# A change to a kernel

A Trainium2 kernel in raw Bass for eight cores. Each change is traced through the code before it is run; then its result is given, and at the end why.

## The inputs

From the reference program:

~~~python
kernel_name = 'mk_metaformer_d1_conv_nchw512_r2_3c65c9'
~~~

The reference program's inputs, by name, type and shape, before any split over the cores:

~~~text
x: float32 [8, 256, 32, 32]
L0_conv_wq: float32 [256, 256]
L0_conv_bq: float32 [256]
L0_conv_wk: float32 [256, 256]
L0_conv_bk: float32 [256]
L0_conv_wv: float32 [256, 256]
L0_conv_bv: float32 [256]
L0_conv_wo: float32 [256, 256]
L0_conv_bo: float32 [256]
L0_ffn_W_gate: float32 [256, 8]
L0_ffn_b_gate: float32 [8]
L0_ffn_W_thr: float32 [256, 1]
L0_ffn_b_thr: float32 [1]
L0_ffn_W_exp: float32 [8, 256, 256]
L0_ffn_b_exp: float32 [8, 256]
~~~

## The kernel

This version passes the check below. Parts that the changes do not touch are left out, as marked.

~~~python
from contextlib import ExitStack
import concourse.bass as bass
import concourse.mybir as mybir
from concourse.alu_op_type import AluOpType as ALU
F32 = mybir.dt.float32
F32R = mybir.dt.float32r
ACT = mybir.ActivationFunctionType
AX = mybir.AxisListType
CORES = 8
P = 128
C, SIDE = 256, 32
L = SIDE * SIDE
K2 = C // P
TILES = L // P
PAIRS = TILES // 2
HEADS, HD = 8, 32
E = 8
EPS_ATT = 1e-6
EPS_LN1 = 1e-6
EPS_LN2 = 1e-5
THRESHOLD = 0.25
NO_WEIGHT = 1e-30
GC = 10
WC = GC + E * C
CM = C + 2
STACK = 96
ROWS = E + 1
ACCS = 5
EXPERT_BANKS = 3
WARM_UP = 5
BRIDGE = 1
GATE_OPS = 8
GROUPS = [slice(0, GC + 2 * C)] + [slice(GC + 2 * g * C, GC + 2 * (g + 1) * C) for g in (1, 2, 3)]
PIECES = [(0, 0), (1, 0), (0, 1), (1, 1), (0, 2), (1, 2), (0, 3), (1, 3)]
DVE_PIECES = (0, 1, 2, 3, 4)
def need(engine, semaphore, count):
    if count > 0:
        engine.wait_ge(semaphore, count)
def real(t):
    return 0 <= t < TILES
def pair(p):
    return slice(2 * p, 2 * p + 2)
def half(i):
    return slice(i * P, (i + 1) * P)
def build(nc, x_cm, x_tm, wk, wq, wv, wo, b_kq, b_gate, b_value, w_gated, b_exp, out):
    ctx = ExitStack()
    with ctx:
        def sb(name, shape, dt=F32):
            return ctx.enter_context(nc.sbuf_tensor(name, shape, dt))
        def bank(name):
            return ctx.enter_context(nc.psum_tensor(name, [P, 512], F32))
        def sem(name):
            return ctx.enter_context(nc.semaphore(name))
        def f32(ap):
            return ap.bitcast(F32)
        ident = sb("ident", [P, P])
        ones = sb("ones", [P, P])
        mask = sb("mask", [P, K2, P])
        zeros = sb("zeros", [P, E])
# ... lines 60 to 79 left out
        be = sb("be", [STACK, C], F32R)
        x_in = sb("x_in", [P, PAIRS, K2, 2 * P])
        x_tok = sb("x_tok", [P, TILES, C])
        x_res = sb("x_res", [P, TILES, C])
        sums1 = sb("sums1", [P, TILES, 6])
        stats1 = sb("stats1", [P, TILES, 2])
        var1 = sb("var1", [P, TILES])
        rstd1 = sb("rstd1", [P, TILES])
        shift1 = sb("shift1", [P, TILES])
        mean1 = sb("mean1", [P, TILES])
        n1 = sb("n1", [P, TILES, C])
        k_e = sb("k_e", [P, TILES, C])
        k_o = sb("k_o", [P, TILES, C])
        k_acc = sb("k_acc", [P, 2, C])
        k_fold = sb("k_fold", [P, C])
        k_sum = sb("k_sum", [P, C])
        xk = sb("xk", [P, K2 * C])
        kv = sb("kv", [P, K2, P])
        mix = sb("mix", [P, K2, CM])
        q_t = sb("q_t", [P, TILES, C])
        q_e = sb("q_e", [P, TILES, C])
        q_o = sb("q_o", [P, TILES, C])
        q_dot = sb("q_dot", [P, 2, 2, C])
        den = sb("den", [P, TILES, HEADS])
        den_e = sb("den_e", [P, TILES, HEADS])
        z = sb("z", [P, TILES, HEADS])
        qz = sb("qz", [P, 2, 2, C])
        q_turn = sb("q_turn", [P, 2, 2, K2, P])
        x2 = sb("x2", [P, 4, C])
        square = sb("square", [P, C])
        power = sb("power", [P, 4])
        var2 = sb("var2", [P, 4])
        rstd2 = sb("rstd2", [P, 4])
        n2_hi = sb("n2_hi", [P, 2, K2, P], F32R)
        n2_lo = sb("n2_lo", [P, 2, K2, P], F32R)
        logit = sb("logit", [P, 2, E + 1])
        neg_max = sb("neg_max", [P, 2])
        thr_exp = sb("thr_exp", [P, 2])
# ... lines 118 to 124 left out
        w_stack = sb("w_stack", [P, 2, STACK], F32R)
        w_turn = sb("w_turn", [STACK, 2, P], F32R)
        acc = sb("acc", [P, 2, C])
        acc_last = sb("acc_last", [P, 2, C])
        scaled = sb("scaled", [P, 2, 2, C])
        scaled7 = sb("scaled7", [P, 2, C])
        b_term = sb("b_term", [P, 2, C])
        pair_sum = sb("pair_sum", [P, C])
        bias_sum = sb("bias_sum", [P, C])
        triple = sb("triple", [P, C])
        y = sb("y", [P, TILES, C])
        banks = [bank(f"bank{i}") for i in range(8)]
        k_banks = q_banks = banks[0:4]
        expert_banks = banks[0:EXPERT_BANKS]
        p_be = banks[3]
        turn_banks = banks[4:6]
        p_o, p_tq = banks[4], banks[5]
        p_xk, p_kv = banks[6], banks[7]
        mix_banks = (p_xk, p_kv)
        p_tn, p_g = banks[6], banks[7]
        G_EXP = GC + C + 2
        g_exp = p_g[:, G_EXP:G_EXP + E]
        g_sum = p_g[:, G_EXP + E:G_EXP + E + 1]
        chosen = p_g[:, G_EXP + 2 * E:G_EXP + 3 * E]
        w_sum = p_g[:, G_EXP + 3 * E:G_EXP + 3 * E + 1]
        def expert_bank(t, n):
            return expert_banks[(4 * t + n) % EXPERT_BANKS]
        def expert_columns(t, e):
            return expert_bank(t, (e - 1) // 2)[:, (e - 1) % 2 * C:((e - 1) % 2 + 1) * C]
        ld_w = [sem("ld_wk"), sem("ld_wq")]
        ld_wv, ld_wo, ld_bkq, ld_bog, ld_bv, ld_be = (
            sem(n) for n in ("ld_wv", "ld_wo", "ld_bkq", "ld_bog", "ld_bv", "ld_be"))
        ld_e = [sem(f"ld_e{g}") for g in range(len(GROUPS))]
        cm_loaded = [sem(f"cm_loaded{p}") for p in range(PAIRS)]
        tm_loaded = [sem(f"tm_loaded{p}") for p in range(PAIRS)]
        y_stored = sem("y_stored")
        const_set, ones_set = sem("const_set"), sem("ones_set")
        w_mean_done, w_set_in = sem("w_mean_done"), sem("w_set_in")
        wo_mean, wo_set, bo_mean_set = sem("wo_mean"), sem("wo_set"), sem("bo_mean_set")
# ... lines 164 to 169 left out
        keys_added, k_acc_step, k_fold_set = sem("keys_added"), sem("k_acc_step"), sem("k_fold_set")
        ksum_done, k_sum_set, xk_set, kv_done = sem("ksum_done"), sem("k_sum_set"), sem("xk_set"), sem("kv_done")
        kv_set, mix_done, mix_set = sem("kv_set"), sem("mix_done"), sem("mix_set")
        q_projected, q_t_set, q_exp_set, q_set = sem("q_projected"), sem("q_t_set"), sem("q_exp_set"), sem("q_set")
        q_dot_dve, q_dot_gp, den_set, den_e_set, z_set = (
            sem("q_dot_dve"), sem("q_dot_gp"), sem("den_set"), sem("den_e_set"), sem("z_set"))
# ... lines 176 to 186 left out
        CONSTS = 8 + P // HD
        def flat(ap):
            return ap.rearrange("p k l -> p (k l)")
        def heads(ap):
            return ap.rearrange("p t (h d) -> p (t h) d", h=HEADS)
        block = ctx.enter_context(nc.Block())
        @block.sync
        def _(sp):
            def load_image(p):
                sp.dma_start(x_in[:, p].rearrange("p k l -> p (k l)"), x_cm[p]).then_inc(cm_loaded[p], 16)
            def load_tokens(p):
                sp.dma_start(x_tok[:, pair(p)].rearrange("p t c -> p (t c)"), x_tm[p]).then_inc(tm_loaded[p], 16)
            def load_experts(g):
                at = GROUPS[g]
                width = at.stop - at.start
                sp.dma_start(we_raw[:, :, at], w_gated[:, 2 * at.start:2 * at.stop].rearrange("p (k c) -> p k c", c=width)
                             ).then_inc(ld_e[g], 16)
            def load_projection(n, m):
                sp.dma_start(wkq_t[:, n], m).then_inc(ld_w[n], 16)
# ... lines 206 to 231 left out
        def _(gp):
# ... lines 233 to 243 left out
            for h in range(P // HD):
                at = slice(h * HD, (h + 1) * HD)
                gp.memset(mask[at, :, at], 1.0).then_inc(const_set, 1)
            gp.wait_ge(const_set, CONSTS)
            def scale_input(p):
                gp.wait_ge(stats1_set, 2 * p + 2)
                gp.tensor_scalar(var1[:, pair(p)], stats1[:, pair(p), 1], EPS_LN1, 1.0, ALU.add, ALU.mult).then_inc(var1_set, 1)
                gp.wait_ge(var1_set, p + 1)
                gp.tensor_tensor(rstd1[:, pair(p)], var1[:, pair(p)], neg_half[:, 0:2], ALU.pow).then_inc(rstd1_set, 1)
                gp.wait_ge(rstd1_set, p + 1)
                for t in (2 * p, 2 * p + 1):
                    gp.tensor_scalar(shift1[:, t:t + 1], stats1[:, t, 0:1], rstd1[:, t:t + 1], -1.0,
                                     ALU.mult, ALU.mult).then_inc(shift1_set, 1)
            def add_up_keys(p):
                gp.wait_ge(k_set, p + 1)
                if p > 1:
                    gp.wait_ge(k_acc_step, p - 1)
                gp.tensor_tensor(k_acc[:, :], k_o[:, pair(0)] if p == 1 else k_acc[:, :], k_o[:, pair(p)],
                                 ALU.add).then_inc(k_acc_step, 1)
            def fold_keys():
                gp.wait_ge(k_acc_step, PAIRS - 1)
                gp.tensor_tensor(k_fold[:, :], k_acc[:, 0], k_acc[:, 1], ALU.add).then_inc(k_fold_set, 1)
            def add_bias(p):
                if p == 0:
                    gp.wait_ge(ld_bog, 16)
                gp.wait_ge(tm_loaded[p], 16)
                gp.tensor_tensor(x_res[:, pair(p)], x_tok[:, pair(p)], b_o.unsqueeze(1).to_broadcast([P, 2, C]),
                                 ALU.add).then_inc(x_res_set, 1)
            def experts_low(n):
                k, cols = PIECES[n][0], GROUPS[PIECES[n][1]]
                gp.wait_ge(we_hi_set, n + 1)
                gp.tensor_tensor(we_lo[:, k, cols], we_raw[:, k, cols], f32(we_hi[:, k, cols]),
                                 ALU.subtract).then_inc(we_lo_gp, 1)
            def dot_queries(p):
                gp.wait_ge(k_sum_set, 1)
                gp.wait_ge(q_set, p + 1)
                need(gp, den_set, p - 1)
                gp.tensor_tensor(q_dot[:, p % 2], q_o[:, pair(p)], k_sum[:, :].unsqueeze(1).to_broadcast([P, 2, C]),
                                 ALU.mult).then_inc(q_dot_gp, 1)
            def scale_queries(p):
                gp.wait_ge(z_set, p + 1)
                need(gp, q_turned, p - 1)
                gp.tensor_tensor(heads(qz[:, p % 2]), heads(q_o[:, pair(p)]),
                                 z[:, pair(p)].rearrange("p t h -> p (t h)").unsqueeze(2).to_broadcast([P, 2 * HEADS, HD]),
                                 ALU.mult).then_inc(qz_gp, 1)
            def scale_tokens(t):
                i = t % 4
                gp.wait_ge(power_set, t + 1)
                need(gp, w_scale_set, t - 3)
                gp.tensor_scalar(var2[:, i:i + 1], power[:, i:i + 1], 1.0 / C, EPS_LN2, ALU.mult, ALU.add).then_inc(rstd2_step, 1)
                gp.wait_ge(rstd2_step, 2 * t + 1)
                gp.tensor_tensor(rstd2[:, i:i + 1], var2[:, i:i + 1], neg_half[:, 0:1], ALU.pow).then_inc(rstd2_step, 1)
            def stack_weights(t):
                i, row = t % 2, w_row[:, t % 4]
                gp.wait_ge(w_set, t + 1)
                need(gp, w_turned, t - 1)
                gp.tensor_copy(w_stack[:, i, 0:ROWS], row).then_inc(w_stack_step, 1)
                gp.tensor_copy(w_stack[:, i, 64:64 + ROWS], row).then_inc(w_stack_step, 1)
                gp.wait_ge(w_stack_step, 3 * t + 1)
                gp.tensor_tensor(w_stack[:, i, 32:32 + ROWS], row, f32(w_stack[:, i, 0:ROWS]),
                                 ALU.subtract).then_inc(w_stack_step, 1)
            def add_pair(t):
                gp.wait_ge(scaled_set, 2 * t + 2)
                need(gp, bias_sum_set, t)
                gp.tensor_tensor(pair_sum[:, :], scaled[:, t % 2, 0], scaled[:, t % 2, 1], ALU.add).then_inc(pair_set, 1)
            def add_seventh(t):
                gp.wait_ge(scaled7_set, t + 1)
                gp.wait_ge(pair_set, t + 1)
                need(gp, triple_set, t)
                gp.tensor_tensor(bias_sum[:, :], pair_sum[:, :], scaled7[:, t % 2], ALU.add).then_inc(bias_sum_set, 1)
            def add_biases(t):
                gp.wait_ge(b_term_set, t + 1)
                gp.wait_ge(bias_sum_set, t + 1)
                need(gp, y_set, t)
                gp.tensor_tensor(triple[:, :], bias_sum[:, :], b_term[:, t % 2], ALU.add).then_inc(triple_set, 1)
            def finish(t):
                gp.wait_ge(acc_step, ACCS * (t + 1))
                gp.wait_ge(triple_set, t + 1)
                gp.tensor_tensor(y[:, t], acc[:, t % 2], triple[:, :], ALU.add).then_inc(y_set, 1)
            def step(s):
                if s > 0:
                    if real(s + 1):
                        scale_tokens(s + 1)
                    add_seventh(s - 1)
                stack_weights(s)
                if s == 1:
                    scale_queries(2)
                    dot_queries(3)
                if s == 3:
                    scale_queries(3)
                if s > 0:
                    add_biases(s - 1)
                    finish(s - 1)
                if s == 0:
                    add_bias(3)
                if s < TILES - 1:
                    add_pair(s)
            scale_input(0)
            scale_input(1)
            scale_input(2)
            scale_input(3)
            add_up_keys(1)
            add_up_keys(2)
            add_up_keys(3)
            fold_keys()
            add_bias(0)
            experts_low(5)
            experts_low(6)
            experts_low(7)
            dot_queries(1)
            add_bias(1)
            scale_queries(1)
            scale_tokens(0)
            scale_tokens(1)
            add_bias(2)
            dot_queries(2)
            for s in range(TILES):
                step(s)
        @block.scalar
        def _(act):
            act.dma_start(b_v[:, :], b_value).then_inc(ld_bv, 16)
            def biases_in(n):
                act.wait_ge(ld_bkq, 16)
                at = slice(n * C, (n + 1) * C)
                act.activation(b_kq1[:, at], b_raw[:, at], ACT.Identity, bias=1.0).then_inc(bias_set, 1)
            def output_weights():
                act.wait_ge(ld_wo, 16)
                act.wait_ge(const_set, CONSTS)
                for k in range(K2):
                    act.activation(wo_c[:, k, 0:C], wo_raw[:, k], ACT.Copy, scale=-1.0 / C,
                                   accum_out=wo_c[:, k, C:C + 1]).then_inc(wo_mean, 1)
                for k in range(K2):
                    act.wait_ge(wo_mean, k + 1)
                    act.activation(wo_c[:, k, 0:C], wo_raw[:, k], ACT.Identity, bias=wo_c[:, k, C:C + 1]).then_inc(wo_set, 1)
            def output_bias():
                act.wait_ge(ld_bog, 16)
                act.activation(bo_copy[:, :], b_o, ACT.Copy, scale=1.0 / C, accum_out=bo_mean[:, :]).then_inc(bo_mean_set, 1)
            def biases_high():
                act.wait_ge(ld_be, 16)
                act.activation(be_top[:, :], be_raw[:, :], ACT.Copy).then_inc(be_hi_set, 1)
                act.activation(be[0:64, :], be_raw[0:64, :], ACT.Copy).then_inc(be_hi_set, 1)
            def experts_high(n):
                k, g = PIECES[n]
                act.wait_ge(ld_e[g], 16)
                act.activation(we_hi[:, k, GROUPS[g]], we_raw[:, k, GROUPS[g]], ACT.Copy).then_inc(we_hi_set, 1)
            def normalise(p):
                act.wait_ge(shift1_set, 2 * p + 2)
                for t in (2 * p, 2 * p + 1):
                    act.activation(n1[:, t], x_tok[:, t], ACT.Identity, bias=shift1[:, t:t + 1],
                                   scale=rstd1[:, t:t + 1]).then_inc(n1_set, 1)
            def keys_exp(p):
                if p == 0:
                    act.wait_ge(const_set, CONSTS)
                act.wait_ge(k_t_set, 2 * p + 2)
                act.activation(flat(k_e[:, pair(p)]), k_banks[p][:, :], ACT.Exp, bias=neg_one[:, :]).then_inc(k_exp_set, 1)
            def queries_exp(p):
                act.wait_ge(q_t_set, 2 * p + 2)
                act.activation(flat(q_e[:, pair(p)]), q_banks[p][:, :] if p < 2 else flat(q_t[:, pair(p)]), ACT.Exp,
                               bias=neg_one[:, :]).then_inc(q_exp_set, 1)
            def key_sums_out():
                act.wait_ge(ksum_done, 1)
                act.activation(k_sum[:, :], p_tq[:, 0:C], ACT.Copy).then_inc(k_sum_set, 1)
            def products_out():
                act.wait_ge(keys_added, PAIRS)
                act.activation(xk[:, :], p_xk[:, :], ACT.Copy).then_inc(xk_set, 1)
            def mix_out():
                for d in range(K2):
                    act.wait_ge(mix_done, d + 1)
                    act.activation(mix[:, d], mix_banks[d][:, 0:CM], ACT.Copy).then_inc(mix_set, 1)
            def queries_out(p):
                act.wait_ge(q_turned, p + 1)
                need(act, attended, 2 * (p - 1))
                act.activation(q_turn[:, p % 2].rearrange("p t k l -> p (t k l)"), p_tq[:, :], ACT.Copy).then_inc(q_turn_set, 1)
            def token_power(t):
                i = t % 4
                act.wait_ge(x2_set, 2 * t + 1)
                need(act, rstd2_step, 2 * (t - 4) + 1)
                act.activation(square[:, :], x2[:, i], ACT.Square, accum_out=power[:, i:i + 1]).then_inc(power_set, 1)
            def tokens_high(t):
                act.wait_ge(n_turned, t + 1)
                need(act, experts_done, 4 * (t - 1))
                act.activation(flat(n2_hi[:, t % 2]), p_tn[:, 0:C], ACT.Copy).then_inc(n2_hi_set, 1)
            def gate_exp(t):
                i = t % 2
                act.wait_ge(gate_step, GATE_OPS * t + 1)
                act.activation(thr_exp[:, i:i + 1], logit[:, i, E:E + 1], ACT.Exp, scale=-1.0).then_inc(thr_exp_set, 1)
                act.wait_ge(gate_step, GATE_OPS * t + 2)
                act.activation(g_exp, logit[:, i, 0:E], ACT.Exp, bias=neg_max[:, i:i + 1],
                               accum_out=g_sum).then_inc(g_exp_set, 1)
            def scale_pair(t):
                i = t % 2
                act.wait_ge(experts_done, 4 * t + 2)
                act.wait_ge(w_scale_set, t + 1)
                need(act, pair_set, t - 1)
                act.activation(scaled[:, i, 0], expert_columns(t, 3), ACT.Copy, scale=w_scale[:, i, 3:4]).then_inc(scaled_set, 1)
                act.activation(scaled[:, i, 1], expert_columns(t, 4), ACT.Copy, scale=w_scale[:, i, 4:5]).then_inc(scaled_set, 1)
            def scale_seventh(t):
                i = t % 2
                act.wait_ge(experts_done, 4 * t + 4)
                need(act, bias_sum_set, t - 1)
                act.activation(scaled7[:, i], expert_columns(t, 7), ACT.Copy, scale=w_scale[:, i, 7:8]).then_inc(scaled7_set, 1)
            def weights_out(t):
                act.wait_ge(w_turned, t + 1)
                need(act, be_done, t - 1)
                to_turn = p_tq if t == TILES - 1 else p_be
                act.activation(w_turn[:, t % 2], to_turn[0:STACK, 0:P], ACT.Copy).then_inc(w_turn_set, 1)
            def bias_out(t):
                act.wait_ge(be_done, t + 1)
                need(act, triple_set, t - 1)
                act.activation(b_term[:, t % 2], p_be[:, 0:C], ACT.Copy).then_inc(b_term_set, 1)
            def step(s):
                gate_exp(s)
                if s > 0:
                    scale_seventh(s - 1)
                if real(s + 1):
                    tokens_high(s + 1)
                if s % 2 == 0 and real(s + 2):
                    queries_out(s // 2 + 1)
                if s < TILES - 1:
                    scale_pair(s)
                if s > 0:
                    bias_out(s - 1)
                if real(s + 2):
                    token_power(s + 2)
                weights_out(s)
            biases_in(0)
            keys_exp(0)
            normalise(0)
            biases_in(1)
            normalise(1)
            keys_exp(1)
            normalise(2)
            keys_exp(2)
            experts_high(0)
            normalise(3)
            keys_exp(3)
            experts_high(1)
            experts_high(2)
            output_bias()
            queries_exp(0)
            output_weights()
            experts_high(3)
            key_sums_out()
            products_out()
            experts_high(4)
            experts_high(5)
            experts_high(6)
            queries_exp(1)
            experts_high(7)
            biases_high()
            queries_out(0)
            mix_out()
            queries_exp(2)
            token_power(0)
            tokens_high(0)
            token_power(1)
            queries_exp(3)
            for s in range(TILES):
                step(s)
        @block.vector
        def _(dve):
            def weights_in(n):
                dve.wait_ge(w_mean_done, n + 1)
                for k in range(K2):
                    dve.tensor_tensor(kq_w[n][:, k], turn_banks[n][:, 0:C], wkq_t[:, n, k], ALU.add).then_inc(w_set_in, 1)
            def biases_low():
                dve.wait_ge(be_hi_set, 1)
                dve.tensor_tensor(be[64:STACK, :], be_raw[64:STACK, :], f32(be_top[64:STACK, :]),
                                  ALU.subtract).then_inc(be_set, 1)
            def experts_low(n):
                k, cols = PIECES[n][0], GROUPS[PIECES[n][1]]
                dve.wait_ge(we_hi_set, n + 1)
                dve.tensor_tensor(we_lo[:, k, cols], we_raw[:, k, cols], f32(we_hi[:, k, cols]),
                                  ALU.subtract).then_inc(we_lo_dve, 1)
            def input_stats(p):
                dve.wait_ge(tm_loaded[p], 16)
                for t in (2 * p, 2 * p + 1):
                    dve.bn_stats(sums1[:, t], x_tok[:, t]).then_inc(sums1_set, 1)
                for t in (2 * p, 2 * p + 1):
                    dve.wait_ge(sums1_set, t + 1)
                    dve.bn_aggr(stats1[:, t], sums1[:, t]).then_inc(stats1_set, 1)
            def input_means():
                dve.wait_ge(bo_mean_set, 1)
                dve.wait_ge(stats1_set, TILES)
                dve.tensor_scalar(mean1[:, :], stats1[:, :, 0], bo_mean[:, :], None, ALU.add).then_inc(mean1_set, 1)
            def keys_out(p):
                if p == 0:
                    dve.wait_ge(bias_set, 1)
                dve.wait_ge(k_projected, 2 * p + 2)
                dve.wait_ge(rstd1_set, p + 1)
                for i in range(2):
                    t, at = 2 * p + i, slice(i * C, (i + 1) * C)
                    dve.scalar_tensor_tensor(k_banks[p][:, at], k_banks[p][:, at], rstd1[:, t:t + 1], b_kq1[:, 0:C],
                                             ALU.mult, ALU.add).then_inc(k_t_set, 1)
            def keys_map(p):
                dve.wait_ge(k_exp_set, p + 1)
                dve.scalar_tensor_tensor(flat(k_o[:, pair(p)]), flat(k_e[:, pair(p)]), 1.0, k_banks[p][:, :],
                                         ALU.min, ALU.max).then_inc(k_set, 1)
            def queries_in(p):
                if p == 0:
                    dve.wait_ge(bias_set, 2)
                dve.wait_ge(q_projected, 2 * p + 2)
                for i in range(2):
                    t, at = 2 * p + i, slice(i * C, (i + 1) * C)
                    dve.scalar_tensor_tensor(q_banks[p][:, at] if p < 2 else q_t[:, t], q_banks[p][:, at], rstd1[:, t:t + 1],
                                             b_kq1[:, C:2 * C], ALU.mult, ALU.add).then_inc(q_t_set, 1)
            def queries_map(p):
                dve.wait_ge(q_exp_set, p + 1)
                dve.scalar_tensor_tensor(flat(q_o[:, pair(p)]), flat(q_e[:, pair(p)]), 1.0,
                                         q_banks[p][:, :] if p < 2 else flat(q_t[:, pair(p)]),
                                         ALU.min, ALU.max).then_inc(q_set, 1)
            def dot_queries(p):
                dve.wait_ge(k_sum_set, 1)
                dve.wait_ge(q_set, p + 1)
                dve.tensor_tensor(q_dot[:, p % 2], q_o[:, pair(p)], k_sum[:, :].unsqueeze(1).to_broadcast([P, 2, C]),
                                  ALU.mult).then_inc(q_dot_dve, 1)
            def denominator_sums(p):
                if p == 0:
                    dve.wait_ge(q_dot_dve, 1)
                else:
                    dve.wait_ge(q_dot_gp, p)
                dve.tensor_reduce(den[:, pair(p)].rearrange("p t h -> p (t h)"), heads(q_dot[:, p % 2]), AX.X,
                                  ALU.add).then_inc(den_set, 1)
            def invert_denominators(p):
                dve.wait_ge(den_set, p + 1)
                dve.tensor_scalar(den_e[:, pair(p)], den[:, pair(p)], EPS_ATT, None, ALU.add).then_inc(den_e_set, 1)
                dve.wait_ge(den_e_set, p + 1)
                dve.reciprocal(z[:, pair(p)], den_e[:, pair(p)]).then_inc(z_set, 1)
            def scale_queries(p):
                dve.wait_ge(z_set, p + 1)
                dve.tensor_tensor(heads(qz[:, p % 2]), heads(q_o[:, pair(p)]),
                                  z[:, pair(p)].rearrange("p t h -> p (t h)").unsqueeze(2).to_broadcast([P, 2 * HEADS, HD]),
                                  ALU.mult).then_inc(qz_dve, 1)
            def mask_kv():
                dve.wait_ge(kv_done, 1)
                dve.wait_ge(const_set, CONSTS)
                dve.tensor_tensor(flat(kv[:, :, :]), p_kv[:, 0:C], flat(mask[:, :, :]), ALU.mult).then_inc(kv_set, 1)
            def residual(t):
                dve.wait_ge(attended, t + 1)
                dve.wait_ge(x_res_set, t // 2 + 1)
                if t == 0:
                    dve.wait_ge(mean1_set, 1)
                need(dve, n_turned, t - 3)
                need(dve, w_stack_step, 3 * (t - 3))
                need(dve, power_set, t - 3)
                dve.scalar_tensor_tensor(x2[:, t % 4], p_o[:, 0:C], mean1[:, t:t + 1], x_res[:, t],
                                         ALU.subtract, ALU.add).then_inc(x2_set, 1)
                dve.tensor_tensor(w_row[:, t % 4, E:ROWS], mean1[:, t:t + 1], p_o[:, C:C + 1], ALU.subtract).then_inc(x2_set, 1)
            def tokens_low(t):
                dve.wait_ge(n2_hi_set, t + 1)
                dve.tensor_tensor(flat(n2_lo[:, t % 2]), p_tn[:, 0:C], f32(flat(n2_hi[:, t % 2])),
                                  ALU.subtract).then_inc(n2_lo_set, 1)
            def gate_logits(t):
                i = t % 2
                if t == 0:
                    dve.wait_ge(ld_bog, 16)
                dve.wait_ge(gated, t + 1)
                dve.wait_ge(rstd2_step, 2 * t + 2)
                dve.scalar_tensor_tensor(logit[:, i], p_g[:, 0:E + 1], rstd2[:, t % 4:t % 4 + 1], b_g,
                                         ALU.mult, ALU.add).then_inc(gate_step, 1)
                dve.wait_ge(gate_step, GATE_OPS * t + 1)
                dve.tensor_reduce(neg_max[:, i:i + 1], logit[:, i, 0:E], AX.X, ALU.max, negate=True).then_inc(gate_step, 1)
            def gate_choice(t):
                i = t % 2
                at = slice(i, i + 1)
                dve.wait_ge(thr_exp_set, t + 1)
                dve.tensor_scalar(thr_den[:, at], thr_exp[:, at], 1.0, 1.0 / THRESHOLD, ALU.add, ALU.mult).then_inc(gate_step, 1)
                dve.wait_ge(gate_step, GATE_OPS * t + 3)
                dve.reciprocal(thr_inv[:, at], thr_den[:, at]).then_inc(gate_step, 1)
                dve.wait_ge(gate_step, GATE_OPS * t + 4)
                dve.wait_ge(g_exp_set, t + 1)
                dve.tensor_tensor(cut[:, at], g_sum, thr_inv[:, at], ALU.mult).then_inc(gate_step, 1)
                dve.wait_ge(gate_step, GATE_OPS * t + 5)
                dve.scalar_tensor_tensor(chosen, g_exp, cut[:, at], zeros[:, :], ALU.subtract, ALU.max,
                                         accum_out=w_sum).then_inc(gate_step, 1)
                dve.wait_ge(gate_step, GATE_OPS * t + 6)
                dve.tensor_scalar(w_top[:, at], w_sum, NO_WEIGHT, None, ALU.max).then_inc(gate_step, 1)
                dve.wait_ge(gate_step, GATE_OPS * t + 7)
                dve.reciprocal(w_inv[:, at], w_top[:, at]).then_inc(gate_step, 1)
                dve.wait_ge(gate_step, GATE_OPS * t + 8)
                need(dve, scaled7_set, t - 1)
                dve.tensor_scalar(w_scale[:, i], chosen, w_inv[:, at], rstd2[:, t % 4:t % 4 + 1],
                                  ALU.mult, ALU.mult).then_inc(w_scale_set, 1)
                dve.tensor_scalar(w_row[:, t % 4, 0:E], chosen, w_inv[:, at], None, ALU.mult).then_inc(w_set, 1)
            def add(t, e, base=None):
                i = t % 2
                psum = p_g[:, GC:GC + C]
                if e:
                    psum = expert_columns(t, e)
                    dve.wait_ge(acc_step, ACCS * t + (e if e < 3 else e - 2))
                    dve.wait_ge(experts_done, 4 * t + (e - 1) // 2 + 1)
                else:
                    dve.wait_ge(w_scale_set, t + 1)
                    need(dve, y_set, t - 1)
                dve.scalar_tensor_tensor(acc[:, i], psum, w_scale[:, i, e:e + 1], acc[:, i] if base is None else base,
                                         ALU.mult, ALU.add).then_inc(acc_step, 1)
            def step(s):
                gate_choice(s)
                add(s, 0, x2[:, s % 4])
                if s > 0:
                    add(s, 1)
                if real(s + 1):
                    tokens_low(s + 1)
                if s == 0:
                    add(s, 1)
                add(s, 2)
                if s == 0:
                    queries_map(3)
                add(s, 5)
                if s == 0:
                    denominator_sums(2)
                    invert_denominators(2)
                if s == 2:
                    denominator_sums(3)
                    invert_denominators(3)
                if real(s + 2):
                    residual(s + 2)
                if real(s + 1):
                    gate_logits(s + 1)
                add(s, 6)
            def last_step_of_all():
                t, i = TILES - 1, (TILES - 1) % 2
                even, odd = acc_last[:, 0], acc_last[:, 1]
                gate_choice(t)
                def add_last(e, chain, base):
                    if e > 1:
                        dve.wait_ge(last_step, e - 1)
                    if e:
                        dve.wait_ge(experts_done, 4 * t + (e - 1) // 2 + 1)
                    dve.scalar_tensor_tensor(chain, expert_columns(t, e) if e else p_g[:, GC:GC + C], w_scale[:, i, e:e + 1],
                                             base, ALU.mult, ALU.add).then_inc(last_step, 1)
                dve.wait_ge(w_scale_set, t + 1)
                add_last(0, even, x2[:, t % 4])
                dve.wait_ge(experts_done, 4 * t + 1)
                dve.tensor_scalar(odd, expert_columns(t, 1), w_scale[:, i, 1:2], None, ALU.mult).then_inc(last_step, 1)
                add_last(2, even, even)
                add_last(3, odd, odd)
                add_last(4, even, even)
                add_last(5, odd, odd)
                add_last(6, even, even)
                dve.wait_ge(last_step, 6)
                dve.wait_ge(be_done, TILES)
                dve.tensor_tensor(odd, p_o[:, 0:C], odd, ALU.add).then_inc(last_step, 1)
                dve.wait_ge(last_step, 8)
                dve.tensor_tensor(even, even, odd, ALU.add).then_inc(last_step, 1)
                dve.wait_ge(last_step, 9)
                dve.wait_ge(experts_done, 4 * t + 4)
                dve.scalar_tensor_tensor(y[:, t], expert_columns(t, 7), w_scale[:, i, 7:8], even,
                                         ALU.mult, ALU.add).then_inc(last_step, 1)
            dve.memset(cen_n[:, :], -1.0 / C).then_inc(ones_set, 1)
            dve.memset(ones[:, :], 1.0).then_inc(ones_set, 1)
            weights_in(0)
            input_stats(0)
# ... lines 697 to 700 left out
            keys_out(1)
            keys_out(2)
            input_stats(3)
            keys_map(1)
            weights_in(1)
            keys_map(2)
            keys_out(3)
            keys_map(3)
            queries_in(0)
            experts_low(0)
            queries_map(0)
            experts_low(1)
            experts_low(2)
            input_means()
            dot_queries(0)
            denominator_sums(0)
            invert_denominators(0)
            scale_queries(0)
            queries_in(1)
            mask_kv()
            queries_map(1)
            experts_low(3)
            queries_in(2)
            denominator_sums(1)
            invert_denominators(1)
            residual(0)
            experts_low(4)
            queries_map(2)
            tokens_low(0)
            queries_in(3)
            residual(1)
            biases_low()
            gate_logits(0)
            for s in range(TILES - 1):
                step(s)
            last_step_of_all()
        @block.tensor
        def _(pe):
            def product(to, terms, first=True, last=True):
                for n, (a, b) in enumerate(terms):
                    m = pe.matmul(to, a, b, start=first and n == 0, stop=last and n == len(terms) - 1)
                return m
            def parts(a, b):
                return [(a[k], b[k]) for k in range(K2)]
            def chunks(buf, at):
                return [buf[:, k, at] for k in range(K2)]
            def warm_up(n):
                for _ in range(n):
                    pe.matmul(p_kv[:, 0:P], cen_n[:, :], cen_n[:, :], start=True, stop=True)
            def weight_means(n):
                pe.wait_ge(ld_w[n], 16)
                product(turn_banks[n][:, 0:C], [(cen_n[:, :], wkq_t[:, n, k]) for k in range(K2)]).then_inc(w_mean_done, 1)
            def project(t, n, to, signal):
                p, i = t // 2, t % 2
                product(to[:, i * C:(i + 1) * C], [(x_in[:, p, k, half(i)], kq_w[n][:, k]) for k in range(K2)]).then_inc(signal, 1)
            def project_keys(p):
                if p == 0:
                    pe.wait_ge(w_set_in, K2)
                pe.wait_ge(cm_loaded[p], 16)
                for t in (2 * p, 2 * p + 1):
                    project(t, 0, k_banks[p], k_projected)
            def project_queries(p, tiles=2, at=0):
                if p == 0:
                    pe.wait_ge(w_set_in, 2 * K2)
                pe.wait_ge(k_set, p + 1)
                for t in range(2 * p + at, 2 * p + at + tiles):
                    project(t, 1, q_banks[p], q_projected)
            def add_keys(p):
                pe.wait_ge(n1_set, 2 * p + 2)
                pe.wait_ge(k_set, p + 1)
                for t in (2 * p, 2 * p + 1):
                    for c in range(K2):
                        last = pe.matmul(p_xk[:, c * C:(c + 1) * C], n1[:, t, half(c)], k_o[:, t],
                                         start=t == 0 and c == 0, stop=t == TILES - 1, skip_group_check=True)
                last.then_inc(keys_added, 1)
            def sum_keys():
                pe.wait_ge(k_fold_set, 1)
                pe.wait_ge(ones_set, 2)
                pe.matmul(p_tq[:, 0:C], ones[:, :], k_fold[:, :], start=True, stop=True).then_inc(ksum_done, 1)
            def form_kv():
                pe.wait_ge(xk_set, 1)
                pe.wait_ge(ld_wv, 16)
                for v in range(K2):
                    for c in range(K2):
                        pe.matmul(p_kv[:, half(v)], wv_t[:, c, half(v)], xk[:, c * C + v * P:c * C + (v + 1) * P],
                                  start=v == 0 and c == 0, stop=False, skip_group_check=True)
            def value_bias():
                pe.wait_ge(k_sum_set, 1)
                pe.wait_ge(ld_bv, 16)
                for v in range(K2):
                    last = pe.matmul(p_kv[:, half(v)], b_v[:, half(v)], k_sum[0:1, half(v)], start=False, stop=True,
                                     skip_group_check=True)
                last.then_inc(kv_done, 1)
            def form_mix():
                pe.wait_ge(kv_set, 1)
                pe.wait_ge(wo_set, K2)
                for d, to in enumerate(mix_banks):
                    pe.matmul(to[:, 0:CM], kv[:, d], wo_c[:, d], start=True, stop=True).then_inc(mix_done, 1)
            def turn_queries(p):
                if p == 0:
                    pe.wait_ge(qz_dve, 1)
                    pe.wait_ge(w_set_in, 2 * K2)
                    pe.wait_ge(const_set, 2)
                else:
                    pe.wait_ge(qz_gp, p)
                need(pe, q_turn_set, p)
                for i in range(2):
                    for k in range(K2):
                        last = pe.transpose(p_tq[:, (i * K2 + k) * P:(i * K2 + k + 1) * P], qz[:, p % 2, i, half(k)], ident[:, :])
                last.then_inc(q_turned, 1)
            def attend(t):
                p, i = t // 2, t % 2
                pe.wait_ge(q_turn_set, p + 1)
                if t == 0:
                    pe.wait_ge(mix_set, K2)
                need(pe, x2_set, 2 * t)
                product(p_o[:, 0:CM], [(q_turn[:, p % 2, i, k], mix[:, k]) for k in range(K2)]).then_inc(attended, 1)
            def turn_tokens(t):
                pe.wait_ge(x2_set, 2 * t + 1)
                if t == 0:
                    pe.wait_ge(mix_set, 1)
                need(pe, n2_lo_set, t)
                for k in range(K2):
                    last = pe.transpose(p_tn[:, half(k)], x2[:, t % 4, half(k)], ident[:, :])
                last.then_inc(n_turned, 1)
            def weight_columns(t, to, at, width):
                i, cols, all_tokens = t % 2, slice(at, at + width), slice(0, P)
                high, low = chunks(n2_hi[:, i], all_tokens), chunks(n2_lo[:, i], all_tokens)
                w_hi, w_lo = chunks(we_hi, cols), chunks(we_lo, cols)
                product(to, parts(high, w_hi) + parts(high, w_lo), last=False)
                pe.wait_ge(n2_lo_set, t + 1)
                return product(to, parts(low, w_hi), first=False)
            def split_ready(g):
                done = range(1 + max(n for n in range(len(PIECES)) if PIECES[n][1] == g))
                pe.wait_ge(we_lo_dve, len([n for n in done if n in DVE_PIECES]))
                need(pe, we_lo_gp, len([n for n in done if n not in DVE_PIECES]))
            def gate(t):
                if t == 0:
                    split_ready(0)
                    pe.wait_ge(mix_set, K2)
                pe.wait_ge(n2_hi_set, t + 1)
                need(pe, acc_step, ACCS * (t - 1) + 1)
                need(pe, w_set, t)
                weight_columns(t, p_g[:, 0:GC + C], 0, GC + C).then_inc(gated, 1)
            def bank_free(t, n):
                use = 4 * t + n - EXPERT_BANKS
                if use < 0 and n < 2:
                    pe.wait_ge(q_set, n + 1)
                elif use < 0:
                    pe.wait_ge(q_t_set, 2 * (n + 1))
                elif use % 4 == 0 and use // 4 == TILES - 1:
                    pe.wait_ge(last_step, 3)
                elif use % 4 == 1:
                    pe.wait_ge(scaled_set, 2 * (use // 4) + 2)
                elif use % 4 == 3:
                    pe.wait_ge(scaled7_set, use // 4 + 1)
                elif use % 4 == 0:
                    pe.wait_ge(acc_step, ACCS * (use // 4) + 3)
                else:
                    pe.wait_ge(acc_step, ACCS * (use // 4) + 5)
            def experts(t, n):
                if t == 0:
                    split_ready(min(n + 1, 3))
                bank_free(t, n)
                width = 2 * C if n < 3 else C
                weight_columns(t, expert_bank(t, n)[:, 0:width], GC + (2 * n + 1) * C, width).then_inc(experts_done, 1)
            def turn_weights_out(t):
                pe.wait_ge(w_stack_step, 3 * t + 3)
                if t == 0:
                    pe.wait_ge(q_t_set, TILES)
                if t < TILES - 1:
                    need(pe, b_term_set, t)
                    pe.transpose(p_be[0:STACK, 0:P], f32(w_stack[:, t % 2]), ident[:, :]).then_inc(w_turned, 1)
                else:
                    pe.wait_ge(q_turn_set, PAIRS)
                    pe.transpose(p_tq[0:STACK, 0:P], f32(w_stack[:, t % 2]), ident[:, :]).then_inc(w_turned, 1)
            def expert_biases(t):
                if t == 0:
                    pe.wait_ge(be_hi_set, 2)
                    pe.wait_ge(be_set, 1)
                pe.wait_ge(w_turn_set, t + 1)
                if t == TILES - 1:
                    pe.wait_ge(x2_set, 2 * TILES)
                pe.matmul((p_o if t == TILES - 1 else p_be)[:, 0:C], w_turn[:, t % 2], be[:, :], start=True, stop=True).then_inc(be_done, 1)
            def step(s):
                experts(s, 0)
                experts(s, 1)
                if real(s + 1):
                    turn_tokens(s + 1)
                if s % 2 == 0 and real(s + 2):
                    turn_queries(s // 2 + 1)
                if s > 0:
                    expert_biases(s - 1)
                experts(s, 2)
                if real(s + 2):
                    attend(s + 2)
                turn_weights_out(s)
                if real(s + 1):
                    gate(s + 1)
                experts(s, 3)
            def last_step_of_all():
                s = TILES - 1
                experts(s, 0)
                experts(s, 1)
                expert_biases(s - 1)
                turn_weights_out(s)
                experts(s, 2)
                expert_biases(s)
                experts(s, 3)
            pe.wait_ge(ones_set, 1)
            warm_up(WARM_UP)
            weight_means(0)
            warm_up(BRIDGE)
            project_keys(0)
            project_keys(1)
            project_keys(2)
            project_keys(3)
            weight_means(1)
            add_keys(0)
            add_keys(1)
            project_queries(0)
            add_keys(2)
            add_keys(3)
            sum_keys()
            project_queries(1)
            form_kv()
            value_bias()
            project_queries(2)
            turn_queries(0)
            form_mix()
            project_queries(3, 1)
            attend(0)
            project_queries(3, 1, 1)
            turn_tokens(0)
            attend(1)
            gate(0)
            for s in range(TILES - 1):
                step(s)
            last_step_of_all()
def kernel(**inputs):
    import numpy as _np
    import concourse.bacc as _bacc
    from concourse import mybir as _mybir
    from concourse.bass_utils import run_bass_kernel_spmd as _run
    def given(name):
        return _np.asarray(inputs[name])
    def fold(a):
        return _np.ascontiguousarray(a.reshape(K2, P, a.shape[-1]).transpose(1, 0, 2))
    nc = _bacc.Bacc("TRN2", target_bir_lowering=False, num_devices=CORES)
    x = given("x").reshape(CORES, C, L)
    x_cm = x.reshape(CORES, K2, P, PAIRS, 2 * P).transpose(0, 3, 2, 1, 4).reshape(CORES, PAIRS, P, K2 * 2 * P)
    x_tm = x.transpose(0, 2, 1).reshape(CORES, PAIRS, 2, P, C).transpose(0, 1, 3, 2, 4).reshape(CORES, PAIRS, P, 2 * C)
    x_cm, x_tm = _np.ascontiguousarray(x_cm), _np.ascontiguousarray(x_tm)
    def spread(*names):
        rows = _np.concatenate([given(name) for name in names])
        return _np.ascontiguousarray(_np.broadcast_to(rows, (P, rows.size)))
# ... lines 957 to 961 left out
    stacked = _np.zeros((STACK, C), b_exp.dtype)
    for at in (0, 32, 64):
        stacked[at:at + E] = b_exp
        stacked[at + E] = 1.0
    shared = {
        "wk": fold(given("L0_conv_wk").T),
# ... lines 968 to 977 left out
    args = [nc.dram_tensor(f"in_{name}", a.shape, _mybir.dt.from_np(a.dtype), kind="ExternalInput").ap()
            for name, a in first.items()]
    args.append(nc.dram_tensor("out_x", (TILES, P, C), _mybir.dt.float32, kind="ExternalOutput").ap())
# ... lines 981 to 987 left out
~~~

## The check

Each version is built for the chip and then run in the instruction-level simulator with its race detector on. The run must end, and the outputs must be finite and agree with the reference within bounds. A version can fail by a data race, a semaphore race, a deadlock, NaN or inf, wrong values, a read of memory that it has not written, or a refusal by the build. The simulator fills memory that was never written with NaN and refuses most reads of bytes that still belong to an earlier tile.

## Change 1, to the kernel above

~~~diff
--- before.py
+++ after.py
@@ -32,7 +32,7 @@
 GATE_OPS = 8
 GROUPS = [slice(0, GC + 2 * C)] + [slice(GC + 2 * g * C, GC + 2 * (g + 1) * C) for g in (1, 2, 3)]
 PIECES = [(0, 0), (1, 0), (0, 1), (1, 1), (0, 2), (1, 2), (0, 3), (1, 3)]
-DVE_PIECES = (0, 1, 2, 3, 4)
+DVE_PIECES = (0, 1, 2, 3, 4, 5, 6, 7)
 def need(engine, semaphore, count):
     if count > 0:
         engine.wait_ge(semaphore, count)
@@ -96,7 +96,6 @@
         xk = sb("xk", [P, K2 * C])
         kv = sb("kv", [P, K2, P])
         mix = sb("mix", [P, K2, CM])
-        q_t = sb("q_t", [P, TILES, C])
         q_e = sb("q_e", [P, TILES, C])
         q_o = sb("q_o", [P, TILES, C])
         q_dot = sb("q_dot", [P, 2, 2, C])
@@ -140,8 +139,9 @@
         turn_banks = banks[4:6]
         p_o, p_tq = banks[4], banks[5]
         p_xk, p_kv = banks[6], banks[7]
-        mix_banks = (p_xk, p_kv)
         p_tn, p_g = banks[6], banks[7]
+        p_ksum = banks[6][:, C:2 * C]
+        mix_banks = (p_o, p_kv)
         G_EXP = GC + C + 2
         g_exp = p_g[:, G_EXP:G_EXP + E]
         g_sum = p_g[:, G_EXP + E:G_EXP + E + 1]
@@ -347,9 +347,6 @@
             add_up_keys(3)
             fold_keys()
             add_bias(0)
-            experts_low(5)
-            experts_low(6)
-            experts_low(7)
             dot_queries(1)
             add_bias(1)
             scale_queries(1)
@@ -398,11 +395,11 @@
                 act.activation(flat(k_e[:, pair(p)]), k_banks[p][:, :], ACT.Exp, bias=neg_one[:, :]).then_inc(k_exp_set, 1)
             def queries_exp(p):
                 act.wait_ge(q_t_set, 2 * p + 2)
-                act.activation(flat(q_e[:, pair(p)]), q_banks[p][:, :] if p < 2 else flat(q_t[:, pair(p)]), ACT.Exp,
+                act.activation(flat(q_e[:, pair(p)]), q_banks[p][:, :], ACT.Exp,
                                bias=neg_one[:, :]).then_inc(q_exp_set, 1)
             def key_sums_out():
                 act.wait_ge(ksum_done, 1)
-                act.activation(k_sum[:, :], p_tq[:, 0:C], ACT.Copy).then_inc(k_sum_set, 1)
+                act.activation(k_sum[:, :], p_ksum, ACT.Copy).then_inc(k_sum_set, 1)
             def products_out():
                 act.wait_ge(keys_added, PAIRS)
                 act.activation(xk[:, :], p_xk[:, :], ACT.Copy).then_inc(xk_set, 1)
@@ -483,8 +480,8 @@
             queries_exp(0)
             output_weights()
             experts_high(3)
+            products_out()
             key_sums_out()
-            products_out()
             experts_high(4)
             experts_high(5)
             experts_high(6)
@@ -545,17 +542,17 @@
                 dve.wait_ge(q_projected, 2 * p + 2)
                 for i in range(2):
                     t, at = 2 * p + i, slice(i * C, (i + 1) * C)
-                    dve.scalar_tensor_tensor(q_banks[p][:, at] if p < 2 else q_t[:, t], q_banks[p][:, at], rstd1[:, t:t + 1],
+                    dve.scalar_tensor_tensor(q_banks[p][:, at], q_banks[p][:, at], rstd1[:, t:t + 1],
                                              b_kq1[:, C:2 * C], ALU.mult, ALU.add).then_inc(q_t_set, 1)
             def queries_map(p):
                 dve.wait_ge(q_exp_set, p + 1)
                 dve.scalar_tensor_tensor(flat(q_o[:, pair(p)]), flat(q_e[:, pair(p)]), 1.0,
-                                         q_banks[p][:, :] if p < 2 else flat(q_t[:, pair(p)]),
+                                         q_banks[p][:, :],
                                          ALU.min, ALU.max).then_inc(q_set, 1)
             def dot_queries(p):
+                dve.wait_ge(q_set, p + 1)
                 dve.wait_ge(k_sum_set, 1)
-                dve.wait_ge(q_set, p + 1)
-                dve.tensor_tensor(q_dot[:, p % 2], q_o[:, pair(p)], k_sum[:, :].unsqueeze(1).to_broadcast([P, 2, C]),
+                dve.tensor_tensor(q_dot[:, p % 2], q_o[:, pair(p)], p_ksum.unsqueeze(1).to_broadcast([P, 2, C]),
                                   ALU.mult).then_inc(q_dot_dve, 1)
             def denominator_sums(p):
                 if p == 0:
@@ -716,21 +713,24 @@
             denominator_sums(0)
             invert_denominators(0)
             scale_queries(0)
+            mask_kv()
             queries_in(1)
-            mask_kv()
             queries_map(1)
             experts_low(3)
             queries_in(2)
+            experts_low(4)
+            queries_map(2)
+            residual(0)
             denominator_sums(1)
             invert_denominators(1)
-            residual(0)
-            experts_low(4)
-            queries_map(2)
             tokens_low(0)
             queries_in(3)
             residual(1)
+            experts_low(5)
+            gate_logits(0)
+            experts_low(6)
+            experts_low(7)
             biases_low()
-            gate_logits(0)
             for s in range(TILES - 1):
                 step(s)
             last_step_of_all()
@@ -776,7 +776,8 @@
             def sum_keys():
                 pe.wait_ge(k_fold_set, 1)
                 pe.wait_ge(ones_set, 2)
-                pe.matmul(p_tq[:, 0:C], ones[:, :], k_fold[:, :], start=True, stop=True).then_inc(ksum_done, 1)
+                pe.wait_ge(xk_set, 1)
+                pe.matmul(p_ksum, ones[:, :], k_fold[:, :], start=True, stop=True).then_inc(ksum_done, 1)
             def form_kv():
                 pe.wait_ge(xk_set, 1)
                 pe.wait_ge(ld_wv, 16)
@@ -844,10 +845,8 @@
                 weight_columns(t, p_g[:, 0:GC + C], 0, GC + C).then_inc(gated, 1)
             def bank_free(t, n):
                 use = 4 * t + n - EXPERT_BANKS
-                if use < 0 and n < 2:
+                if use < 0:
                     pe.wait_ge(q_set, n + 1)
-                elif use < 0:
-                    pe.wait_ge(q_t_set, 2 * (n + 1))
                 elif use % 4 == 0 and use // 4 == TILES - 1:
                     pe.wait_ge(last_step, 3)
                 elif use % 4 == 1:
@@ -867,7 +866,7 @@
             def turn_weights_out(t):
                 pe.wait_ge(w_stack_step, 3 * t + 3)
                 if t == 0:
-                    pe.wait_ge(q_t_set, TILES)
+                    pe.wait_ge(q_set, PAIRS)
                 if t < TILES - 1:
                     need(pe, b_term_set, t)
                     pe.transpose(p_be[0:STACK, 0:P], f32(w_stack[:, t % 2]), ident[:, :]).then_inc(w_turned, 1)
@@ -921,8 +920,9 @@
             project_queries(0)
             add_keys(2)
             add_keys(3)
+            project_queries(1, 1)
             sum_keys()
-            project_queries(1)
+            project_queries(1, 1, 1)
             form_kv()
             value_bias()
             project_queries(2)
~~~

### Trace

1. The diff in order.
 - `DVE_PIECES` grows to all eight pieces, which changes the counts on `we_lo_dve` and `we_lo_gp`.
 - `q_t` is deleted from SBUF.
 - `mix_banks` becomes (bank 4, bank 7), and `p_ksum` names bank 6 columns 256:512.
 - gp loses `experts_low(5..7)`.
 - ACT `queries_exp` reads `q_banks[p]` for every p. `key_sums_out` reads `p_ksum` and now follows `products_out`.
 - DVE `queries_in` and `queries_map` use PSUM for every p. `dot_queries` reads `p_ksum` and swaps its two waits. The prologue is reordered and gains `experts_low(5..7)`.
 - PE `sum_keys` waits `xk_set` and writes `p_ksum`.
 - `bank_free` waits `q_set` for n = 0, 1, 2. `turn_weights_out(0)` waits `q_set` 4.
 - PE splits `project_queries(1)` around `sum_keys`.

2. Piece counts. `split_ready(g)` at g = 0, 1, 2, 3 takes done = 0..1, 0..3, 0..5, 0..7, so `we_lo_dve` must reach 2, 4, 6, 8. The gp count is 0 each time, and `need` skips it. DVE issues pieces 0, 1, 2, then 3, 4, 5, 6, 7 in ascending order, so each count names the right pieces. All eight precede `step(0)`. Every piece waits `we_hi_set` n+1, which ACT raises in the same order. The counts close.

3. Does `p_ksum` overwrite keys products still being read? `products_out` reads all 512 columns of bank 6 and raises `xk_set`. `sum_keys` has `pe.wait_ge(xk_set, 1)` before its matmul. Its `start=True` clears the bank's written bits, but the xk group ended with `add_keys(3)`, so no later matmul accumulates there. This access is ordered.

4. Do ACT and DVE read bank 6 together? The Trainium skill's PSUM page counts two engines reading one bank and quadrant as a collision. ACT's copy to `k_sum` raises `k_sum_set` on completion, and DVE waits `k_sum_set` 1 before `dot_queries(0)`. That wait also carries `ksum_done` from PE through ACT. Reads are separated.

5. When does PE next write bank 6? Formerly `form_mix` wrote it; now d = 0 goes to bank 4. The next writer is `turn_tokens(0)`, behind `x2_set` 1 from `residual(0)`. On DVE, `denominator_sums(0)` waits `q_dot_dve` 1 before `residual(0)`, so the PSUM read has completed. PE has also seen `k_sum_set` in `value_bias`. Ordered against both readers.

6. Operand legality of `dot_queries(0)`: `q_o` is SBUF, `p_ksum` the only PSUM input, broadcast with step 0, fp32; output is SBUF. The gp version keeps `k_sum` in SBUF, which it must. The in-place queries write fp32 to PSUM from DVE, with one PSUM input. All legal.

7. Bank 4 for mix. The earlier user is `weight_means(0)`, read by `weights_in(0)`; PE observed `w_set_in` 2 in `project_keys(0)` and 4 in `project_queries(0)`. `form_mix` writes columns 0:258, ACT copies, raising `mix_set` to 2. `attend(0)` waits `mix_set` K2 = 2 before overwriting bank 4. Bank 7: `form_mix` d = 1 waits `kv_set`, after DVE's read; `gate(0)` waits `mix_set` 2. Closed.

8. Bank 5 loses the key sum. `turn_queries(0)` waits `w_set_in` 4, so the read of `weight_means(1)` is over. No other reader remains.

9. Are banks 2 and 3 freed late enough now? `queries_in(2)` needs `q_projected` 6 and writes bank 2; ACT reads at `q_t_set` 6; DVE reads again at `q_exp_set` 3 and raises `q_set` 3. `experts(0,2)` takes bank (0+2)%3 = 2 and waits `q_set` 3. Bank 3 is `p_be`: its first transpose waits `q_set` 4, raised by `queries_map(3)` after ACT's read. `experts(0,3)` uses bank 0 with use = 0 and keeps `acc_step` 3. The old `q_t_set` waits are replaced by later ones.

10. Split projection. `project_queries(1, 1)` does tile 2 and the second call tile 3, giving `q_projected` 3 and 4. DVE and ACT touch bank 1 only after count 4. The second start clears bits only, and tile 2's group is complete.

11. Is there a cycle around the key sum? PE `add_keys(3)` raises `keys_added` 4; ACT `products_out` raises `xk_set`; PE `sum_keys` also needs `k_fold_set`, from gp, which needs `k_set` 4 only. Then `key_sums_out` runs, and `k_sum_set` releases DVE `dot_queries(0)` and PE `value_bias`. ACT ahead of this needs `queries_exp(0)`, with `q_t_set` 2 from DVE before its stall. No cycle.

12. Middle of the prologue. DVE `mask_kv` waits `kv_done`, which needs only `xk_set`, `k_sum_set` and loads. Then `queries_in(1)` gives `q_t_set` 4, ACT `queries_exp(1)`, DVE `queries_map(1)`. ACT `queries_out(0)` needs `q_turned`, raised after `qz_dve` 1, already issued. `mix_out` needs `kv_set`, set already. `queries_exp(2)` needs `q_t_set` 6, given by `queries_in(2)`. `queries_map(2)` follows, then `residual(0)` with `attended` 1 and `x_res_set` 1 from gp `add_bias(0)`, which precedes gp `dot_queries(1)`. This part advances.

13. End of the prologue. `denominator_sums(1)` needs `q_dot_gp` 1, which gp issues at `q_set` 2. `tokens_low(0)` needs ACT `tokens_high(0)`, after `token_power(0)` at `x2_set` 1. `queries_in(3)` needs tile 7, projected before `turn_tokens(0)`. `residual(1)` gives `x2_set` 4, ACT `token_power(1)` needs 3, then `queries_exp(3)` finds `q_t_set` 8. `gate_logits(0)` needs `gated` 1 and `rstd2_step` 2; neither needs pieces 6 and 7.

14. First loop trip: could `q_set` 4 lock PE? DVE reaches `queries_map(3)` after `add(0,2)`, needing `experts_done` 1, plus `tokens_low(1)`, needing PE `turn_tokens(1)`. Both PE calls precede `turn_weights_out(0)`. `add(0,5)` afterwards needs `experts_done` 3, also earlier on PE. The middle and last trips keep their waits; `bank_free(7,3)` has use 28 and still takes `last_step` 3.

15. Deleted `q_t`: every printed use is rewritten. Lines 697 to 700 and the other omitted lines are not shown, and nothing printed requires `q_t` there.

16. Forecast: pass. The riskiest new access is DVE's PSUM read of `p_ksum` in bank 6, closed by `dve.wait_ge(k_sum_set, 1)` in front and by the `x2_set` wait of `turn_tokens(0)` behind. Remaining doubt rests on the unprinted lines.

Verdict before the run: it passes the check (chance of passing: 90 in 100).

### Result

The version passed the check.

## Why change 1 passed

A near version failed with a data race:

~~~text
PsumBankConflict: PSUM bank conflict (core 0): Activation READ(bank6) and the earlier DVE READ(bank6) both use PSUM bank 6, partitions 0-31, and nothing orders them: the earlier instruction is DVE instruction #42 and engine Activation is only synchronized with DVE instructions through #36.
Prior Instruction I-680 : DVE TensorTensor wait:S[ksum_done]>=1 out=[dt.float32@q_dot_set:[[1024, 128], [1, 512]]] in=[dt.float32@q_o_set:[[2048, 128], [1, 512]], dt.float32@bank6_set+256:[[512, 128], [0, 2], [1, 256]]] op=AluOpType.mult  update:S[q_dot_dve]++1
[cut]
~~~

From that version to this one:

~~~diff
--- before.py
+++ after.py
@@ -552,5 +552,5 @@
             def dot_queries(p):
                 dve.wait_ge(q_set, p + 1)
-                dve.wait_ge(ksum_done, 1)
+                dve.wait_ge(k_sum_set, 1)
                 dve.tensor_tensor(q_dot[:, p % 2], q_o[:, pair(p)], p_ksum.unsqueeze(1).to_broadcast([P, 2, C]),
                                   ALU.mult).then_inc(q_dot_dve, 1)
@@ -714,6 +714,6 @@
             invert_denominators(0)
             scale_queries(0)
+            mask_kv()
             queries_in(1)
-            mask_kv()
             queries_map(1)
             experts_low(3)
@@ -721,15 +721,15 @@
             experts_low(4)
             queries_map(2)
-            experts_low(5)
+            residual(0)
             denominator_sums(1)
             invert_denominators(1)
-            residual(0)
+            tokens_low(0)
             queries_in(3)
-            tokens_low(0)
+            residual(1)
+            experts_low(5)
+            gate_logits(0)
             experts_low(6)
-            residual(1)
             experts_low(7)
             biases_low()
-            gate_logits(0)
             for s in range(TILES - 1):
                 step(s)
~~~

The easiest place to break was bank 6 just after the key sum. Two engines read it there: ACT with `act.activation(k_sum[:, :], p_ksum, ACT.Copy)` and DVE with `p_ksum` in `dot_queries(0)`. `dve.wait_ge(k_sum_set, 1)` keeps them apart, because ACT raises `k_sum_set` only when its copy has completed.

In the near version that line was `dve.wait_ge(ksum_done, 1)`. ACT's `key_sums_out` waits the same `ksum_done`, so PE's one increment released both readers. The message names DVE `TensorTensor` I-680 with `S[ksum_done]>=1`, reading `bank6_set+256`, against an Activation READ of bank 6. ACT was synchronized with DVE only through #36, while the read is #42. The Activation instruction is cut off, but the code leaves only the `key_sums_out` copy: `products_out` is ordered before the DVE read by `xk_set` and `sum_keys`, and `tokens_high(0)` after it by the `x2_set` of `residual(0)`. The other lines that differ only reorder DVE calls after `dot_queries(0)`, so they do not order this pair.

The deciding rule is in the message and in the Trainium skill's PSUM page: two engines on one bank and quadrant need ordering, even read against read. Before the change DVE read `k_sum` in SBUF.

Afterwards `denominator_sums(0)` waits `q_dot_dve` 1 ahead of `residual(0)`, whose `x2_set` releases `turn_tokens(0)`. This protects the DVE read from PE's next write to bank 6. The pass is a simulator result; a chip was not run.

The trace in hindsight. Step 4 decided it, and step 5 closed the other side with PE's next write. Step 11 is false where it says `k_fold_set` comes "from gp, which needs `k_set` 4 only": gp first runs `scale_input(0)` to `scale_input(3)`, waiting `stats1_set` up to 8, `var1_set` and `rstd1_set` up to 4, and `fold_keys` waits `k_acc_step` 3. No cycle follows from these, and the run ended. The other counts recount correctly, among them `we_lo_dve` 2, 4, 6, 8 and `use` 28 for `bank_free(7, 3)`. Step 15 left lines 697 to 700 and others open; the pass settles that doubt for the build and the simulator.

To carry over. When a change makes a second engine read a PSUM bank directly, check that its wait is on the other reader's completion, not merely on the producer's semaphore that releases both readers.
